# Moving the next batch's node split (high and low halves) into the gate loop on ScalarE and VectorE

A Trainium2 kernel in raw Bass, reviewed for correctness before it was run.

## The reference

~~~python
import numpy as np
import jax
import jax.numpy as jnp
def _softmax(x, axis=-1):
    return jax.nn.softmax(x, axis=axis)
def _gelu(x):
    return jax.nn.gelu(x, approximate=True)
def _silu(x):
    return jax.nn.silu(x)
def _sigmoid(x):
    return jax.nn.sigmoid(x)
def _layernorm(x, axis=-1, eps=1e-05):
    m = jnp.mean(x, axis=axis, keepdims=True)
    v = jnp.var(x, axis=axis, keepdims=True)
    return (x - m) / jnp.sqrt(v + eps)
def _scatter_add(tgt, idx, src, axis=0):
    return tgt.at[idx].add(src)
def _segment_sum(src, seg, n):
    return jax.ops.segment_sum(src, seg, n)
kernel_name = 'mk_adj_resnorm_d1_adj_r2_e34f85'
def setup_inputs(seed: int=0):
    np.random.seed(seed)
    _w = jnp.asarray
    def _rec_inputs():
        import jax
        import jax.numpy as jnp
        _gk = jax.random.key(seed)
        x = 7.22e-05 + 1 * jax.random.normal(jax.random.fold_in(_gk, 1), (8, 1024, 256), jnp.float32)
        _a = jax.random.bernoulli(jax.random.fold_in(_gk, 2), 0.00390625, (1024, 1024))
        _a = jnp.logical_or(_a, jnp.swapaxes(_a, -1, -2))
        _a = jnp.logical_or(_a, jnp.eye(1024, dtype=bool))
        _af = _a.astype(jnp.float32)
        _af = _af * jax.random.uniform(jax.random.fold_in(_gk, 3), (1024, 1024), jnp.float32, 0.05, 0.00390622)
        adj = _af
        return (x, adj)
    x, adj = _rec_inputs()
    def _L0_gnn_setup():
        import jax, jax.numpy as jnp
        import numpy as np
        B, N, D, T = (64, 128, 256, 3)
        def _lin(v, W, b):
            return jnp.einsum('...i,oi->...o', v, W) + b
        key = jax.random.key(seed)
        ks = jax.random.split(key, 12)
        s2 = 1.0 / np.sqrt(2 * D)
        s1 = 1.0 / np.sqrt(D)
        return {'x': jax.random.normal(ks[0], (B, N, D), jnp.float32), 'in_mat': jax.random.uniform(ks[1], (N, N), jnp.float32) / N, 'out_mat': jax.random.uniform(ks[2], (N, N), jnp.float32) / N, 'w3_w': jax.random.normal(ks[3], (D, 2 * D), jnp.float32) * s2, 'w3_b': jnp.zeros((D,), jnp.float32), 'u3_w': jax.random.normal(ks[4], (D, D), jnp.float32) * s1, 'u3_b': jnp.zeros((D,), jnp.float32), 'w4_w': jax.random.normal(ks[5], (D, 2 * D), jnp.float32) * s2, 'w4_b': jnp.zeros((D,), jnp.float32), 'w5_w': jax.random.normal(ks[6], (D, 2 * D), jnp.float32) * s2, 'w5_b': jnp.zeros((D,), jnp.float32), 'u5_w': jax.random.normal(ks[7], (D, D), jnp.float32) * s1, 'u5_b': jnp.zeros((D,), jnp.float32)}
    _L0_gnn_all = _L0_gnn_setup()
    _L0_gnn_in = {k: v for k, v in _L0_gnn_all.items() if k in ('w3_w', 'w3_b', 'u3_w', 'u3_b', 'w4_w', 'w4_b', 'w5_w', 'w5_b', 'u5_w', 'u5_b')}
    del _L0_gnn_all
    return {'x': x, 'adj': adj, 'L0_gnn_w3_w': _L0_gnn_in['w3_w'], 'L0_gnn_w3_b': _L0_gnn_in['w3_b'], 'L0_gnn_u3_w': _L0_gnn_in['u3_w'], 'L0_gnn_u3_b': _L0_gnn_in['u3_b'], 'L0_gnn_w4_w': _L0_gnn_in['w4_w'], 'L0_gnn_w4_b': _L0_gnn_in['w4_b'], 'L0_gnn_w5_w': _L0_gnn_in['w5_w'], 'L0_gnn_w5_b': _L0_gnn_in['w5_b'], 'L0_gnn_u5_w': _L0_gnn_in['u5_w'], 'L0_gnn_u5_b': _L0_gnn_in['u5_b']}
def reference(x, adj, L0_gnn_w3_w, L0_gnn_w3_b, L0_gnn_u3_w, L0_gnn_u3_b, L0_gnn_w4_w, L0_gnn_w4_b, L0_gnn_w5_w, L0_gnn_w5_b, L0_gnn_u5_w, L0_gnn_u5_b):
    import jax
    import jax.numpy as jnp
    def _L0_gnn_ref(x, in_mat, out_mat, w3_w, w3_b, u3_w, u3_b, w4_w, w4_b, w5_w, w5_b, u5_w, u5_b):
        import jax, jax.numpy as jnp
        import numpy as np
        B, N, D, T = (64, 128, 256, 3)
        def _lin(v, W, b):
            return jnp.einsum('...i,oi->...o', v, W) + b
        h = x
        for _ in range(T):
            a_in = jnp.einsum('nm,bmd->bnd', in_mat, h)
            a_out = jnp.einsum('nm,bmd->bnd', out_mat, h)
            av = jnp.concatenate([a_in, a_out], axis=-1)
            z = jax.nn.sigmoid(_lin(av, w3_w, w3_b) + _lin(h, u3_w, u3_b))
            r = jax.nn.sigmoid(_lin(av, w4_w, w4_b) + _lin(h, u3_w, u3_b))
            hv = jnp.tanh(_lin(av, w5_w, w5_b) + _lin(r * h, u5_w, u5_b))
            h = (1.0 - z) * h + z * hv
        return h
    x = _layernorm(x + _L0_gnn_ref(x, adj, adj, L0_gnn_w3_w, L0_gnn_w3_b, L0_gnn_u3_w, L0_gnn_u3_b, L0_gnn_w4_w, L0_gnn_w4_b, L0_gnn_w5_w, L0_gnn_w5_b, L0_gnn_u5_w, L0_gnn_u5_b), axis=-1)
    return x
_drawn_inputs = setup_inputs
def setup_inputs(seed=0):
    import zlib
    import numpy as np
    out = dict(_drawn_inputs(seed))
    spreads = {'L0_gnn_w3_b': (0.0, 0.46),
     'L0_gnn_u3_b': (0.0, 0.407),
     'L0_gnn_w4_b': (0.0, 0.8),
     'L0_gnn_w5_b': (0.0, 0.1),
     'L0_gnn_u5_b': (0.0, 0.1)}
    factors = {'L0_gnn_w3_w': 2.983, 'L0_gnn_w4_w': 7.184}
    for name, (base, spread) in spreads.items():
        noise = np.random.default_rng([zlib.crc32(name.encode()), seed]).standard_normal(out[name].shape)
        drawn = base * np.exp(spread * noise) if base else spread * noise
        out[name] = jnp.asarray(drawn.astype(out[name].dtype))
    for name, factor in factors.items():
        out[name] = (out[name] * factor).astype(out[name].dtype)
    return out
~~~

## The kernel before

This version passed the check below.

~~~python
from contextlib import ExitStack
import concourse.bass as bass
from concourse import mybir
F32 = mybir.dt.float32
F32R = mybir.dt.float32r
ALU = mybir.AluOpType
ACT = mybir.ActivationFunctionType
P = 128
STEPS = 3
EPS = 1e-5
DMA = 16
EXCHANGE = 16 * DMA
def gnn_program(nc, x, adj, w3_w, w3_b, u3_w, u3_b, w4_w, w4_b, w5_w, w5_b, u5_w, u5_b, out):
    B, N, D = x.shape
    Q, SQ = 4, 32
    KT = N // P
    DT = D // P
    CH = 512
    CHUNKS = N // CH
    TAIL = CH // P
    KC = KT // 2
    PAIRS = B // 2
    POS = 2 * STEPS
    assert CHUNKS == 2 and DT == 2 and B % 2 == 0 and N % CH == 0
    with ExitStack() as ctx:
        def sb(name, shape, dt=F32):
            return ctx.enter_context(nc.sbuf_tensor(name, shape, dt))
        def sem(name):
            return ctx.enter_context(nc.semaphore(name))
        ident = sb("ident", [P, P])
        adjT_hi = sb("adjT_hi", [P, KT, N], F32R)
        adjT_lo = sb("adjT_lo", [P, KT, N], F32R)
        W = ("u3", "w4", "w3", "w5", "u5")
        w_hi = {w: sb(f"{w}T_hi", [P, DT, D], F32R) for w in W}
        w_lo = {w: sb(f"{w}T_lo", [P, DT, D], F32R) for w in W}
        bias_row = sb("bias_row", [5 * DT, P])
        bias_in = sb("bias_in", [P, 5, DT])
        bias = sb("bias", [P, 3, DT])
        minus_half = sb("minus_half", [P, KT])
        hT = [sb(f"hT{i}", [P, Q, DT, N // Q]) for i in range(2)]
        hnat_hi = sb("hnat_hi", [P, KT, D], F32R)
        hnat_lo = sb("hnat_lo", [P, KT, D], F32R)
        blocks = sb("blocks", [P, Q, DT * KT * SQ])
        h_nodes = sb("h_nodes", [P, Q, DT, KT, SQ])
        x_in = sb("x_in", [P, KT, D])
        x_res = sb("x_res", [P, KT, D])
        stats = sb("stats", [P, KT, 6])
        mean2 = sb("mean2", [P, KT])
        minus_mean = sb("minus_mean", [P, KT])
        shift = sb("shift", [P, KT])
        dev = sb("dev", [P, KT])
        sq_dev = sb("sq_dev", [P, KT])
        sum_sq = sb("sum_sq", [P, KT])
        var_eps = sb("var_eps", [P, KT])
        rstd = sb("rstd", [P, KT])
        agg_hi = [sb(f"agg_hi{c}", [P, DT, CH], F32R) for c in range(2)]
        agg_lo = [sb(f"agg_lo{c}", [P, DT, CH], F32R) for c in range(2)]
        mov_hi = [sb(f"mov_hi{c}", [P, DT, CH], F32R) for c in range(2)]
        mov_lo = [sb(f"mov_lo{c}", [P, DT, CH], F32R) for c in range(2)]
        zbuf = [sb(f"zbuf{c}", [P, DT, CH]) for c in range(2)]
        rbuf = [sb(f"rbuf{c}", [P, DT, CH]) for c in range(2)]
        slot = [ctx.enter_context(nc.psum_tensor(f"slot{i}", [P, DT, CH], F32)) for i in range(4)]
        stage4 = [zbuf[0], zbuf[1], rbuf[0], rbuf[1]]
        adj_row = [t[:].rearrange("p a n -> p (a n)") for t in stage4]
        adj_row += [t[:, i * N:(i + 1) * N] for t in (x_res[:].rearrange("p k d -> p (k d)"),
                                                      h_nodes[:].rearrange("p i a k d -> p (i a k d)"))
                    for i in range(2)]
        w_row = {w: stage4[i] for i, w in enumerate(("w3", "w4", "w5"))}
        w_row["u3"] = rbuf[1][:, 0, :].rearrange("p (a i) -> p a i", a=DT)
        w_row["u5"] = rbuf[1][:, 1, :].rearrange("p (a i) -> p a i", a=DT)
        s_adj = [sem(f"adj_row_loaded{j}") for j in range(KT)]
        s_w = sem("weights_loaded")
        s_b = sem("biases_loaded")
        s_x_half = sem("first_half_of_first_x_loaded")
        s_xin = sem("x_in_loaded")
        s_xres = sem("x_res_loaded")
        s_stored = sem("stored")
        s_ident0 = sem("ident_zeroed")
        s_ident = sem("ident_ready")
        s_half = sem("minus_half_ready")
        s_adjT = sem("adj_transposed")
        s_adj_hi = sem("adj_hi_ready")
        s_adj_lo = sem("adj_lo_ready")
        s_wsum = sem("weight_halves_added")
        s_wT = sem("weights_transposed")
        s_w_hi = sem("weights_hi_ready")
        s_w_lo = sem("weights_lo_ready")
        s_bias_in = sem("bias_transposed")
        s_bias = sem("bias_ready")
        s_end_V = sem("last_V_done")
        s_end_cand = sem("last_candidate_ready")
        s_end_diff = sem("last_candidate_minus_h")
        s_end_step = sem("last_z_times_difference")
        s_end_h = sem("last_h_updated")
        s_end_T = sem("last_h_transposed")
        s_end_out = sem("last_rows_ready")
        s_A = sem("A_done")
        s_S = sem("S_done")
        s_R = sem("R_done")
        s_Z = sem("Z_done")
        s_V = sem("V_done")
        s_prep = sem("exchanged")
        s_fin = sem("final_exchanged")
        s_nat_hi = sem("nat_hi_ready")
        s_h_hi = sem("h_hi_ready")
        s_agg_hi = sem("agg_hi_ready")
        s_S_cp = sem("S_copied")
        s_r = sem("r_ready")
        s_rh_hi = sem("rh_hi_ready")
        s_z = sem("z_ready")
        s_cand = sem("candidate_ready")
        s_blocks = sem("blocks_transposed")
        s_fblocks = sem("final_blocks_transposed")
        s_nat_lo = sem("nat_lo_ready")
        s_h_lo = sem("h_lo_ready")
        s_agg_lo = sem("agg_lo_ready")
        s_r_sum = sem("r_summed")
        s_rh = sem("rh_ready")
        s_rh_lo = sem("rh_lo_ready")
        s_z_sum = sem("z_summed")
        s_diff = sem("candidate_minus_h")
        s_step = sem("z_times_difference")
        s_h = sem("h_updated")
        s_res = sem("residual_added")
        s_stat = sem("stats_ready")
        s_halves = sem("halves_combined")
        s_mean = sem("mean_ready")
        s_sq = sem("sq_dev_ready")
        s_var0 = sem("var_ready")
        s_var = sem("var_eps_ready")
        s_rstd = sem("rstd_ready")
        s_shift = sem("shift_ready")
        s_out = sem("out_ready")
        def chunk(i, c):
            return hT[i][:, 2 * c:2 * c + 2, :, :].rearrange("p r a n -> p a r n")
        def like_h(t):
            return t[:].rearrange("p a (r n) -> p a r n", r=2)
        def features(t, a):
            return t[:, :, a * P:(a + 1) * P].rearrange("p k (i d) -> p k i d", i=Q)
        def exchanged(a):
            return h_nodes[:, :, a, :, :].rearrange("p i k d -> p k i d")
        def wide(ps):
            return ps[:].rearrange("p a n -> p (a n)")
        def adj_slot(j):
            return slot[j] if j < 4 else slot[2 + j % 2]
        def adj_columns(t, j):
            return (t[:].rearrange("p k (r j q) -> p k r j q", r=Q, j=KT)[:, :, :, j, :],
                    wide(adj_slot(j)).rearrange("p (k r q) -> p k r q", r=Q, q=SQ))
        def nth(g, c):
            return 2 * g + c + 1
        def turns(eng, turn):
            turn(0, 0, first=True)
            with eng.Fori(0, PAIRS - 1) as p:
                for pos in range(1, POS):
                    turn(p, pos)
                turn(p + 1, 0)
            for pos in range(1, POS):
                turn(PAIRS - 1, pos, last=True)
        def kind(pos, first, last):
            return (pos == 0 and not first) or pos == POS - 1, pos in (0, POS - 1), not (last and pos == POS - 1)
        block = ctx.enter_context(nc.Block())
        @block.sync
        def _(sp):
            def nat(t, n):
                rows = t[n:n + 1, :, :] if isinstance(n, int) else t[bass.ds(n, 1), :, :]
                return rows.rearrange("b (k p) d -> p (b k) d", p=P)
            def last_rows(t, c, h):
                return t[B - 1, :, :].rearrange("(t h c n) d -> h c n t d", t=TAIL, h=2, c=CHUNKS)[h][c]
            def last_tiles(c, h):
                return x_in[h * P // 2:(h + 1) * P // 2, c * TAIL:(c + 1) * TAIL, :]
            def load_adj(j):
                sp.dma_start(adj_row[j], adj[j * P:(j + 1) * P, :]).then_inc(s_adj[j], DMA)
            def load_x_in(n):
                sp.dma_start(x_in[:], nat(x, n)).then_inc(s_xin, DMA)
            def load_x_res(n):
                sp.dma_start(x_res[:], nat(x, n)).then_inc(s_xres, DMA)
            def exchange_to_nodes(done, n, moved):
                for c in range(CHUNKS):
                    sp.wait_ge(done, nth(n, c))
                    for r in (2 * c, 2 * c + 1):
                        for i in range(Q):
                            sp.dma_start(h_nodes[r * SQ:(r + 1) * SQ, i, :, :, :].rearrange("p a k d -> p (a k d)"),
                                         blocks[i * SQ:(i + 1) * SQ, r, :]).then_inc(moved, DMA)
            def exchange_to_features(i_h, done, n, moved):
                for half_ in range(2):
                    sp.wait_ge(done, nth(n, half_))
                    for i in (2 * half_, 2 * half_ + 1):
                        for r in range(Q):
                            sp.dma_start(hT[i_h][i * SQ:(i + 1) * SQ, r, :, :].rearrange("p a n -> p (a n)"),
                                         blocks[r * SQ:(r + 1) * SQ, i, :]).then_inc(moved, DMA)
            for j in range(KC):
                load_adj(j)
            x_0 = nat(x, 0)
            sp.dma_start(x_in[:, 0:KC, :], x_0[:, 0:KC, :]).then_inc(s_x_half, DMA)
            sp.dma_start(x_in[:, KC:KT, :], x_0[:, KC:KT, :]).then_inc(s_xin, DMA)
            for j in range(KC, KT):
                load_adj(j)
            for i, (w, src) in enumerate((("w3", w3_w), ("w4", w4_w), ("w5", w5_w))):
                sp.wait_ge(s_adjT, i + 1)
                sp.dma_start(w_row[w][:], src.rearrange("(a p) i -> p a i", p=P)).then_inc(s_w, DMA)
            sp.wait_ge(s_adjT, KC)
            for w, src in (("u3", u3_w), ("u5", u5_w)):
                sp.dma_start(w_row[w], src.rearrange("(a p) i -> p a i", p=P)).then_inc(s_w, DMA)
            exchange_to_features(0, s_blocks, 0, s_prep)
            sp.wait_ge(s_nat_lo, nth(0, 1))
            load_x_in(1)
            sp.wait_ge(s_adjT, KT)
            load_x_res(0)
            def turn(p, pos, first=False, last=False):
                g = POS * p + pos
                i = pos % 2
                final, fresh, prepare = kind(pos, first, last)
                n = 2 * p - 1 if pos == 0 else 2 * p
                if last and pos == 1:
                    sp.wait_ge(s_nat_lo, nth(g, 1))
                    for c in range(CHUNKS):
                        for h in range(2):
                            sp.dma_start(last_tiles(c, h), last_rows(x, c, h)).then_inc(s_xin, DMA)
                if final:
                    exchange_to_nodes(s_fblocks, n, s_fin)
                if fresh and prepare:
                    exchange_to_features(1 - i, s_blocks, g + 1, s_prep)
                elif not fresh:
                    exchange_to_nodes(s_blocks, g + 1, s_prep)
                if pos == 1 and not last:
                    sp.wait_ge(s_nat_lo, nth(g, 1))
                    load_x_in(2 * p + 2)
                if pos == POS - 1 and not last:
                    sp.wait_ge(s_nat_lo, nth(g + 1, 1))
                    load_x_in(2 * p + 3)
                if final:
                    sp.wait_ge(s_out, n + 1)
                    sp.dma_start(nat(out, n), x_res[:]).then_inc(s_stored, DMA)
                    if not last:
                        sp.wait_ge(s_stored, DMA * (n + 1))
                        load_x_res(n + 1)
            turns(sp, turn)
            for c in range(CHUNKS):
                sp.wait_ge(s_out, B + c)
                if c == 1:
                    sp.wait_ge(s_end_out, 1)
                for h in range(2):
                    sp.dma_start(last_rows(out, c, h), last_tiles(c, h)).then_inc(s_stored, DMA)
            sp.wait_ge(s_stored, DMA * (B - 1 + 2 * CHUNKS))
        @block.gpsimd
        def _(pool):
            nc.gpsimd.memset(ident[:], 0.0).then_inc(s_ident0, 1)
            nc.gpsimd.memset(minus_half[:], -0.5).then_inc(s_half, 1)
            pool.wait_ge(s_ident0, 1)
            nc.gpsimd.affine_select(out=ident[:], in_=ident[:], compare_op=ALU.not_equal, fill=1.0, base=0,
                                    pattern=[[-1, P]], channel_multiplier=1).then_inc(s_ident, 1)
            for i, b in enumerate((w3_b, u3_b, w4_b, w5_b, u5_b)):
                pool.dma_start(bias_row[i * DT:(i + 1) * DT, :], b.rearrange("(a p) -> a p", p=P)).then_inc(s_b, DMA)
            pool.wait_ge(s_half, 1)
            def rows(m, ks):
                pool.wait_ge(s_var, m + 1)
                nc.gpsimd.tensor_tensor(rstd[:, ks], var_eps[:, ks], minus_half[:, ks], ALU.pow).then_inc(s_rstd, 1)
                pool.wait_ge(s_mean, m + 1)
                pool.wait_ge(s_rstd, m + 1)
                nc.gpsimd.tensor_tensor(shift[:, ks], minus_mean[:, ks], rstd[:, ks], ALU.mult).then_inc(s_shift, 1)
            rows(0, slice(0, KT))
            with pool.Fori(1, B - 1) as n:
                pool.wait_ge(s_out, n)
                rows(n, slice(0, KT))
            pool.wait_ge(s_out, B - 1)
            for c in range(CHUNKS):
                rows(B - 1 + c, slice(c * TAIL, (c + 1) * TAIL))
        @block.tensor
        def _(pe):
            def product(ps, stationary, moving, opens=True, closes=True, tiles=range(DT)):
                for a in tiles:
                    todo = [(s, m) for k, (m_hi, m_lo) in enumerate(moving)
                            for s, m in ((stationary(0, k, a), m_hi), (stationary(1, k, a), m_hi),
                                         (stationary(0, k, a), m_lo))]
                    for n, (s, m) in enumerate(todo):
                        last = nc.tensor.matmul(ps[:, a, :], s, m, start=opens and n == 0,
                                                stop=closes and n == len(todo) - 1)
                return last
            def weight(w):
                return lambda low, k, a: (w_hi[w], w_lo[w])[low][:, k, a * P:(a + 1) * P]
            def nodes(low, k, a):
                return (hnat_hi, hnat_lo)[low][:, k, a * P:(a + 1) * P]
            def halves(hi, lo):
                return [(hi[:, k, :], lo[:, k, :]) for k in range(DT)]
            def half_A(c, h, ks=range(KT)):
                def cols(t):
                    return t.rearrange("p (r h n) -> p h r n", r=2, h=2)[:, h]
                for k in ks:
                    for a in range(DT):
                        for n, (stat, mov) in enumerate(((hnat_hi, adjT_hi), (hnat_lo, adjT_hi), (hnat_hi, adjT_lo))):
                            last = nc.tensor.matmul(cols(slot[c][:, a, :]), stat[:, k, a * P:(a + 1) * P],
                                                    cols(mov[:, k, c * CH:(c + 1) * CH]),
                                                    start=(k == 0 and n == 0), stop=(k == KT - 1 and n == 2))
                return last
            def wake_clock(n):
                for _ in range(n):
                    nc.tensor.transpose(slot[0][:, 0, 0:P], ident[:], ident[:])
            def adj_turn(j):
                pe.wait_ge(s_adj[j], DMA)
                if j >= 4:
                    pe.wait_ge(s_adj_lo, j - 1 if j >= 6 else 4)
                for k in range(KT):
                    last = nc.tensor.transpose(wide(adj_slot(j))[:, k * P:(k + 1) * P],
                                               adj_row[j][:, k * P:(k + 1) * P], ident[:])
                last.then_inc(s_adjT, 1)
            def weight_turn(s, ws):
                for i, w in enumerate(ws):
                    for it in range(DT):
                        for ot in range(DT):
                            last = nc.tensor.transpose(slot[s][:, i, it * D + ot * P:it * D + (ot + 1) * P],
                                                       w_row[w][:, ot, it * P:(it + 1) * P], ident[:])
                last.then_inc(s_wT, 1)
            pe.wait_ge(s_ident, 1)
            wake_clock(14)
            for j in range(KC):
                adj_turn(j)
            pe.wait_ge(s_adj_lo, 1)
            wake_clock(26)
            def weights_first():
                pe.wait_ge(s_w, 5 * DMA)
                pe.wait_ge(s_wsum, 3)
                weight_turn(2, ("u3", "w4"))
                weight_turn(3, ("w3", "w5"))
            def weights_last():
                pe.wait_ge(s_w_lo, 1)
                pe.wait_ge(s_b, 5 * DMA)
                nc.tensor.transpose(slot[2][:, 1, 0:5 * DT], bias_row[:], ident[0:5 * DT, 0:5 * DT])
                weight_turn(2, ("u5",))
            def turn(p, pos, first=False, last=False):
                g = POS * p + pos
                prepare = kind(pos, first, last)[2]
                if first:
                    pe.wait_ge(s_adj_lo, KC)
                    pe.wait_ge(s_nat_lo, 1)
                    half_A(0, 0, range(KC))
                    adj_turn(4)
                    adj_turn(5)
                    pe.wait_ge(s_nat_lo, 2)
                    half_A(0, 0, range(KC, KT))
                    adj_turn(6)
                    adj_turn(7)
                    half_A(1, 0)
                    pe.wait_ge(s_adj_lo, KT)
                    weights_first()
                    half_A(0, 1).then_inc(s_A, 1)
                    weights_last()
                    half_A(1, 1).then_inc(s_A, 1)
                else:
                    pe.wait_ge(s_nat_lo, nth(g, 1))
                for c in range(CHUNKS if not first else 0):
                    pe.wait_ge(s_cand, nth(g - 1, c))
                    product(slot[c], nodes, [(adjT_hi[:, k, c * CH:(c + 1) * CH], adjT_lo[:, k, c * CH:(c + 1) * CH])
                                             for k in range(KT)]).then_inc(s_A, 1)
                def do_S(c):
                    pe.wait_ge(s_h_lo, nth(g, c))
                    if first and c == 0:
                        pe.wait_ge(s_w_lo, 3)
                        pe.wait_ge(s_bias_in, 1)
                    elif c == 0:
                        pe.wait_ge(s_r_sum, nth(g - 1, 1))
                    else:
                        pe.wait_ge(s_agg_lo, nth(g, 1))
                    product(slot[2 - c], weight("u3"), halves(mov_hi[c], mov_lo[c])).then_inc(s_S, 1)
                def do_R(c):
                    pe.wait_ge(s_agg_lo, nth(g, c))
                    if c == 1:
                        pe.wait_ge(s_S_cp, nth(g, 0))
                    elif not first:
                        pe.wait_ge(s_z_sum, nth(g - 1, 1))
                    product(slot[3 - c], weight("w4"), halves(agg_hi[c], agg_lo[c])).then_inc(s_R, 1)
                def do_Z(c):
                    if c == 1:
                        pe.wait_ge(s_r_sum, nth(g, 0))
                    product(slot[3 * c], weight("w3"), halves(agg_hi[c], agg_lo[c])).then_inc(s_Z, 1)
                def V_from_aggregate(c):
                    if c == 0:
                        pe.wait_ge(s_z_sum, nth(g, 0))
                    else:
                        pe.wait_ge(s_S_cp, nth(g, 1))
                    product(slot[c], weight("w5"), halves(agg_hi[c], agg_lo[c]), closes=False)
                def V_from_h(c, tiles=range(DT)):
                    pe.wait_ge(s_rh_lo, nth(g, c))
                    return product(slot[c], weight("u5"), halves(mov_hi[c], mov_lo[c]), opens=False, tiles=tiles)
                for c in range(CHUNKS):
                    do_S(c)
                    do_R(c)
                    if prepare or c == 0:
                        do_Z(c)
                if prepare:
                    for c in range(CHUNKS):
                        V_from_aggregate(c)
                        V_from_h(c).then_inc(s_V, 1)
                else:
                    V_from_aggregate(0)
                    for a in range(DT):
                        V_from_h(0, (a,)).then_inc(s_end_V, 1)
                    do_Z(1)
                    V_from_aggregate(1)
                    pe.wait_ge(s_r_sum, nth(g, 1))
                    last_h_to_nodes(0)
                    for a in range(DT):
                        V_from_h(1, (a,)).then_inc(s_end_V, 1)
                    pe.wait_ge(s_z_sum, nth(g, 1))
                    last_h_to_nodes(1)
            def last_h_to_nodes(c):
                for a in range(DT):
                    pe.wait_ge(s_end_h, nth(c, a))
                    for t in range(TAIL):
                        turned = nc.tensor.transpose(wide(slot[2 + c])[:, t * D + a * P:t * D + (a + 1) * P],
                                                     zbuf[c][:, a, t * P:(t + 1) * P], ident[:])
                        if a == DT - 1 and t % 2:
                            turned.then_inc(s_end_T, 1)
            turns(pe, turn)
        @block.scalar
        def _(act):
            def copy(dst, src):
                return nc.scalar.activation(dst, src, ACT.Copy)
            def normalise(m, t, tiles):
                act.wait_ge(s_shift, m + 1)
                for k in tiles:
                    row = nc.scalar.activation(t[:, k, :], t[:, k, :], ACT.Identity, scale=rstd[:, k:k + 1],
                                               bias=shift[:, k:k + 1])
                row.then_inc(s_out, 1)
            def adj_hi(j):
                act.wait_ge(s_adjT, j + 1)
                copy(*adj_columns(adjT_hi, j)).then_inc(s_adj_hi, 1)
            def weight_hi(s, n, ws):
                act.wait_ge(s_wT, n)
                for k, w in enumerate(ws):
                    last = copy(w_hi[w][:].rearrange("p a o -> p (a o)"), slot[s][:, k, :])
                last.then_inc(s_w_hi, 1)
            for j in range(KC):
                adj_hi(j)
            for ks, loaded in ((slice(0, KC), s_x_half), (slice(KC, KT), s_xin)):
                act.wait_ge(loaded, DMA)
                copy(hnat_hi[:, ks, :], x_in[:, ks, :]).then_inc(s_nat_hi, 1)
            for j in range(KC, KT):
                adj_hi(j)
            weight_hi(2, 1, ("u3", "w4"))
            weight_hi(3, 2, ("w3", "w5"))
            def turn(p, pos, first=False, last=False):
                g = POS * p + pos
                final, fresh, prepare = kind(pos, first, last)
                for c in range(CHUNKS):
                    act.wait_ge(s_A, nth(g, c))
                    if not first:
                        act.wait_ge(s_V, nth(g - 1, c))
                    copy(agg_hi[c][:], slot[c][:]).then_inc(s_agg_hi, 1)
                    if first and c == 0:
                        weight_hi(2, 3, ("u5",))
                        copy(bias_in[:].rearrange("p b a -> p (b a)"), slot[2][:, 1, 0:5 * DT]).then_inc(s_bias_in, 1)
                if first:
                    act.wait_ge(s_bias, 3)
                def z(c):
                    act.wait_ge(s_z_sum, nth(g, c))
                    for a in range(DT):
                        gate = nc.scalar.activation(zbuf[c][:, a, :], zbuf[c][:, a, :], ACT.Sigmoid,
                                                    bias=bias[:, 0, a:a + 1])
                    gate.then_inc(s_z, 1)
                def candidate(c, a):
                    return nc.scalar.activation(rbuf[c][:, a, :], slot[c][:, a, :], ACT.Tanh, bias=bias[:, 2, a:a + 1])
                def last_candidate(c):
                    for a in range(DT):
                        act.wait_ge(s_end_V, nth(c, a))
                        candidate(c, a).then_inc(s_end_cand, 1)
                for c in range(CHUNKS):
                    act.wait_ge(s_S, nth(g, c))
                    if not first:
                        act.wait_ge(s_step, nth(g - 1, c))
                    copy(zbuf[c][:], slot[2 - c][:]).then_inc(s_S_cp, 1)
                    act.wait_ge(s_r_sum, nth(g, c))
                    for a in range(DT):
                        r = nc.scalar.activation(rbuf[c][:, a, :], rbuf[c][:, a, :], ACT.Sigmoid,
                                                 bias=bias[:, 1, a:a + 1])
                    r.then_inc(s_r, 1)
                    act.wait_ge(s_rh, nth(g, c))
                    copy(mov_hi[c][:], rbuf[c][:]).then_inc(s_rh_hi, 1)
                    if prepare or c == 0:
                        z(c)
                if not prepare:
                    last_candidate(0)
                    normalise(2 * p, x_res, range(KT))
                    z(1)
                    last_candidate(1)
                    return
                if prepare:
                    act.wait_ge(s_A, nth(g, 1))
                    if fresh:
                        act.wait_ge(s_xin, DMA * (2 * p + (2 if pos == 0 else 3)))
                    else:
                        act.wait_ge(s_prep, EXCHANGE * (g + 2))
                    for a in range(DT):
                        copy(features(hnat_hi, a), features(x_in, a) if fresh else exchanged(a)).then_inc(s_nat_hi, 1)
                for c in range(CHUNKS):
                    act.wait_ge(s_V, nth(g, c))
                    for a in range(DT):
                        cand = candidate(c, a)
                    cand.then_inc(s_cand, 1)
                if final:
                    normalise(2 * p - 1 if pos == 0 else 2 * p, x_res, range(KT))
            turns(act, turn)
            normalise(B - 1, x_in, range(TAIL))
            normalise(B, x_in, range(TAIL, TAIL + TAIL // 2))
        @block.vector
        def _(dve):
            def lo(dst, src, hi):
                return nc.vector.tensor_tensor(dst, src, hi.bitcast(F32), ALU.subtract)
            def adj_lo(j):
                dve.wait_ge(s_adj_hi, j + 1)
                (dst, src), (hi, _) = adj_columns(adjT_lo, j), adj_columns(adjT_hi, j)
                lo(dst, src, hi).then_inc(s_adj_lo, 1)
            def split_nodes(from_x, g):
                for a in range(DT):
                    dve.wait_ge(s_nat_hi, nth(g, a))
                    lo(features(hnat_lo, a), features(x_in, a) if from_x else exchanged(a),
                       features(hnat_hi, a)).then_inc(s_nat_lo, 1)
            def by_blocks(t):
                return t.rearrange("p (b d) -> p b d", d=SQ)
            def blocks_of_x(half_):
                x_v = x_in[:].rearrange("p k (a i d) -> p i a k d", a=DT, i=Q)
                out_v = blocks[:].rearrange("p i (a k q) -> p i a k q", a=DT, k=KT)
                for i in (2 * half_, 2 * half_ + 1):
                    t = nc.vector.transpose(out_v[:, i], x_v[:, i])
                t.then_inc(s_blocks, 1)
            def blocks_of_h(i, g, done):
                for c in range(CHUNKS):
                    dve.wait_ge(s_h, nth(g, c))
                    nc.vector.transpose(by_blocks(blocks[:, 2 * c:2 * c + 2, :].rearrange("p r n -> p (r n)")),
                                        by_blocks(hT[i][:, 2 * c:2 * c + 2, :, :].rearrange("p r a n -> p (r a n)"))
                                        ).then_inc(done, 1)
            for j in range(KC):
                adj_lo(j)
            for h, ks in enumerate((slice(0, KC), slice(KC, KT))):
                dve.wait_ge(s_nat_hi, h + 1)
                lo(hnat_lo[:, ks, :], x_in[:, ks, :], hnat_hi[:, ks, :]).then_inc(s_nat_lo, 1)
            blocks_of_x(0)
            blocks_of_x(1)
            for j in (4, 5):
                adj_lo(j)
            dve.wait_ge(s_w, 5 * DMA)
            for w in ("w3", "w4", "w5"):
                nc.vector.tensor_tensor(w_row[w][:, :, 0:D], w_row[w][:, :, 0:D], w_row[w][:, :, D:2 * D],
                                        ALU.add).then_inc(s_wsum, 1)
            for j in (6, 7):
                adj_lo(j)
            def weight_lo(s, n, ws):
                dve.wait_ge(s_w_hi, n)
                for k, w in enumerate(ws):
                    last = lo(w_lo[w][:].rearrange("p a o -> p (a o)"), slot[s][:, k, :],
                              w_hi[w][:].rearrange("p a o -> p (a o)"))
                last.then_inc(s_w_lo, 1)
            weight_lo(2, 1, ("u3", "w4"))
            weight_lo(3, 2, ("w3", "w5"))
            def update(g, i, c):
                h, cand = chunk(i, c), like_h(rbuf[c])
                dve.wait_ge(s_cand, nth(g, c))
                nc.vector.tensor_tensor(cand, cand, h, ALU.subtract).then_inc(s_diff, 1)
                dve.wait_ge(s_z, nth(g, c))
                dve.wait_ge(s_diff, nth(g, c))
                nc.vector.tensor_tensor(rbuf[c][:], rbuf[c][:], zbuf[c][:], ALU.mult).then_inc(s_step, 1)
                dve.wait_ge(s_step, nth(g, c))
                nc.vector.tensor_tensor(h, h, cand, ALU.add).then_inc(s_h, 1)
            def update_last(c):
                g, i = POS * PAIRS - 1, 1
                for a in range(DT):
                    h = hT[i][:, 2 * c:2 * c + 2, a, :].rearrange("p r (k q) -> p r k q", k=KT)
                    cand, z = rbuf[c][:, a, :], zbuf[c][:, a, :]
                    dve.wait_ge(s_end_cand, nth(c, a))
                    nc.vector.tensor_tensor(cand, cand, hT[i][:, 2 * c:2 * c + 2, a, :], ALU.subtract
                                            ).then_inc(s_end_diff, 1)
                    dve.wait_ge(s_z, nth(g, c))
                    dve.wait_ge(s_end_diff, nth(c, a))
                    nc.vector.tensor_tensor(cand, cand, z, ALU.mult).then_inc(s_end_step, 1)
                    dve.wait_ge(s_end_step, nth(c, a))
                    nc.vector.tensor_tensor(z.rearrange("p (k r q) -> p r k q", k=KT, r=2), h,
                                            cand.rearrange("p (r k q) -> p r k q", k=KT, r=2), ALU.add
                                            ).then_inc(s_end_h, 1)
            def last_residual(c):
                for h in range(2):
                    rows = x_in[:, c * TAIL + 2 * h:c * TAIL + 2 * h + 2, :].rearrange("p k d -> p (k d)")
                    dve.wait_ge(s_end_T, nth(c, h))
                    nc.vector.tensor_tensor(rows, rows, slot[2 + c][:, h, :], ALU.add).then_inc(s_res, 1)
                dve.wait_ge(s_res, DT * (B - 1) + nth(c, 1))
            def residual(n, t):
                dve.wait_ge(s_fin, EXCHANGE * (n + 1))
                for a in range(DT):
                    nc.vector.tensor_tensor(features(t, a), features(t, a), exchanged(a), ALU.add).then_inc(s_res, 1)
            def statistics(t, tiles):
                for k in tiles:
                    nc.vector.bn_stats(stats[:, k, :], t[:, k, :]).then_inc(s_stat, 1)
            def variances(m, tiles, stats_before):
                if not isinstance(m, int) or m > 0:
                    dve.wait_ge(s_shift, m)
                ks = slice(tiles[0], tiles[-1] + 1)
                dve.wait_ge(s_stat, stats_before + len(tiles))
                nc.vector.tensor_tensor(mean2[:, ks], stats[:, ks, 1], stats[:, ks, 4], ALU.add).then_inc(s_halves, 1)
                nc.vector.tensor_tensor(dev[:, ks], stats[:, ks, 1], stats[:, ks, 4], ALU.subtract).then_inc(s_halves, 1)
                nc.vector.tensor_tensor(sum_sq[:, ks], stats[:, ks, 2], stats[:, ks, 5], ALU.add).then_inc(s_halves, 1)
                dve.wait_ge(s_halves, 3 * m + 3)
                nc.vector.tensor_scalar(minus_mean[:, ks], mean2[:, ks], -0.5, None, ALU.mult).then_inc(s_mean, 1)
                nc.vector.scalar_tensor_tensor(sq_dev[:, ks], dev[:, ks], 0.25, dev[:, ks], ALU.mult,
                                               ALU.mult).then_inc(s_sq, 1)
                dve.wait_ge(s_sq, m + 1)
                nc.vector.scalar_tensor_tensor(var_eps[:, ks], sum_sq[:, ks], 1.0 / D, sq_dev[:, ks], ALU.mult,
                                               ALU.add).then_inc(s_var0, 1)
                dve.wait_ge(s_var0, m + 1)
                nc.vector.tensor_scalar(var_eps[:, ks], var_eps[:, ks], EPS, None, ALU.add).then_inc(s_var, 1)
            def turn(p, pos, first=False, last=False):
                g = POS * p + pos
                i = pos % 2
                final, fresh, prepare = kind(pos, first, last)
                n = 2 * p - 1 if pos == 0 else 2 * p
                if not first:
                    update(g - 1, 1 - i, 1)
                if final or not fresh:
                    dve.wait_ge(s_prep, EXCHANGE * (g + 1))
                    blocks_of_h(1 - i, g - 1, s_fblocks if final else s_blocks)
                for c in range(CHUNKS):
                    if pos in (0, 1):
                        dve.wait_ge(s_prep, EXCHANGE * (g + 1))
                    else:
                        dve.wait_ge(s_h, nth(g - 2, c))
                    if not first:
                        dve.wait_ge(s_V, nth(g - 1, c))
                    nc.vector.tensor_copy(like_h(mov_hi[c]), chunk(i, c)).then_inc(s_h_hi, 1)
                    dve.wait_ge(s_h_hi, nth(g, c))
                    lo(like_h(mov_lo[c]), chunk(i, c), like_h(mov_hi[c])).then_inc(s_h_lo, 1)
                for c in range(CHUNKS):
                    if c == 1 and final:
                        dve.wait_ge(s_xres, DMA * (n + 1))
                        residual(n, x_res)
                    dve.wait_ge(s_agg_hi, nth(g, c))
                    lo(agg_lo[c][:], slot[c][:], agg_hi[c][:]).then_inc(s_agg_lo, 1)
                    if first and c == 0:
                        weight_lo(2, 3, ("u5",))
                        dve.wait_ge(s_bias_in, 1)
                        for k, (a, b) in enumerate(((0, 1), (2, 1), (3, 4))):
                            nc.vector.tensor_tensor(bias[:, k, :], bias_in[:, a, :], bias_in[:, b, :],
                                                    ALU.add).then_inc(s_bias, 1)
                if final:
                    dve.wait_ge(s_res, nth(n, 1))
                    statistics(x_res, range(KT))
                    variances(n, range(KT), KT * n)
                def z_sum(c):
                    dve.wait_ge(s_Z, nth(g, c))
                    nc.vector.tensor_tensor(zbuf[c][:], slot[3 * c][:], zbuf[c][:], ALU.add).then_inc(s_z_sum, 1)
                for c in range(CHUNKS):
                    dve.wait_ge(s_R, nth(g, c))
                    dve.wait_ge(s_S_cp, nth(g, c))
                    nc.vector.tensor_tensor(rbuf[c][:], slot[3 - c][:], zbuf[c][:], ALU.add).then_inc(s_r_sum, 1)
                    if fresh and prepare:
                        if c == 0 and final:
                            dve.wait_ge(s_fin, EXCHANGE * (n + 1))
                        elif c == 0:
                            dve.wait_ge(s_prep, EXCHANGE * (g + 1))
                        if c == 0:
                            dve.wait_ge(s_xin, DMA * (2 * p + (2 if pos == 0 else 3)))
                        blocks_of_x(c)
                    dve.wait_ge(s_r, nth(g, c))
                    nc.vector.tensor_tensor(like_h(rbuf[c]), like_h(rbuf[c]), chunk(i, c), ALU.mult).then_inc(s_rh, 1)
                    if prepare or c == 0:
                        z_sum(c)
                    dve.wait_ge(s_rh_hi, nth(g, c))
                    lo(mov_lo[c][:], rbuf[c][:], mov_hi[c][:]).then_inc(s_rh_lo, 1)
                if prepare:
                    split_nodes(fresh, g + 1)
                    update(g, i, 0)
            turns(dve, turn)
            update_last(0)
            dve.wait_ge(s_Z, nth(POS * PAIRS - 1, 1))
            nc.vector.tensor_tensor(zbuf[1][:], slot[3][:], zbuf[1][:], ALU.add).then_inc(s_z_sum, 1)
            dve.wait_ge(s_xin, DMA * (B + 2 * CHUNKS))
            last_residual(0)
            statistics(x_in, range(TAIL))
            update_last(1)
            variances(B - 1, range(TAIL), KT * (B - 1))
            last_residual(1)
            statistics(x_in, range(TAIL, KT))
            variances(B, range(TAIL, KT), KT * (B - 1) + TAIL)
            dve.wait_ge(s_shift, B + 1)
            for k in range(TAIL + TAIL // 2, KT):
                row = nc.vector.tensor_scalar(x_in[:, k, :], x_in[:, k, :], rstd[:, k:k + 1], shift[:, k:k + 1],
                                              ALU.mult, ALU.add)
            row.then_inc(s_end_out, 1)
_INS = ["x", "adj"] + [f"L0_gnn_{n}" for n in ("w3_w", "w3_b", "u3_w", "u3_b", "w4_w", "w4_b", "w5_w", "w5_b", "u5_w", "u5_b")]
def kernel(**inputs):
    import numpy as _np
    import concourse.bacc as _bacc
    from concourse.bass_utils import run_bass_kernel_spmd as _run
    nc = _bacc.Bacc("TRN2", target_bir_lowering=False, num_devices=1)
    arrays, args = {}, []
    for name in _INS:
        a = _np.ascontiguousarray(inputs[name])
        arrays[f"in_{name}_dram"] = a
        args.append(nc.dram_tensor(f"in_{name}_dram", a.shape, mybir.dt.from_np(a.dtype), kind="ExternalInput").ap())
    args.append(nc.dram_tensor("out_dram", inputs["x"].shape, F32, kind="ExternalOutput").ap())
    gnn_program(nc, *args)
    return _run(nc, [arrays], core_ids=[0]).results[0]["out_dram"]
~~~

## The change

At the two positions of a pair where the next product reads a batch straight from `x_in`, the split into `hnat_hi` and `hnat_lo` need not wait for the end of the turn. The change puts ScalarE's two copies between the gate steps of chunk 0, and VectorE's two subtractions after each chunk's `mov_lo`. TensorE then finds the next batch's stationary operand ready earlier, and both engines fill time they would spend waiting. Turns that take their nodes from the exchange keep the split after the gate loop.

~~~diff
--- before.py
+++ after.py
@@ -450,8 +450,16 @@
                         weight_hi(2, 3, ("u5",))
                         copy(bias_in[:].rearrange("p b a -> p (b a)"), slot[2][:, 1, 0:5 * DT]).then_inc(s_bias_in, 1)
                 if first:
                     act.wait_ge(s_bias, 3)
+                def nodes_hi(a):
+                    if a == 0:
+                        act.wait_ge(s_A, nth(g, 1))
+                        if fresh:
+                            act.wait_ge(s_xin, DMA * (2 * p + (2 if pos == 0 else 3)))
+                        else:
+                            act.wait_ge(s_prep, EXCHANGE * (g + 2))
+                    copy(features(hnat_hi, a), features(x_in, a) if fresh else exchanged(a)).then_inc(s_nat_hi, 1)
                 def z(c):
                     act.wait_ge(s_z_sum, nth(g, c))
                     for a in range(DT):
                         gate = nc.scalar.activation(zbuf[c][:, a, :], zbuf[c][:, a, :], ACT.Sigmoid,
@@ -472,26 +480,25 @@
                     for a in range(DT):
                         r = nc.scalar.activation(rbuf[c][:, a, :], rbuf[c][:, a, :], ACT.Sigmoid,
                                                  bias=bias[:, 1, a:a + 1])
                     r.then_inc(s_r, 1)
+                    if c == 0 and fresh and prepare:
+                        nodes_hi(0)
                     act.wait_ge(s_rh, nth(g, c))
                     copy(mov_hi[c][:], rbuf[c][:]).then_inc(s_rh_hi, 1)
                     if prepare or c == 0:
                         z(c)
+                    if c == 0 and fresh and prepare:
+                        nodes_hi(1)
                 if not prepare:
                     last_candidate(0)
                     normalise(2 * p, x_res, range(KT))
                     z(1)
                     last_candidate(1)
                     return
-                if prepare:
-                    act.wait_ge(s_A, nth(g, 1))
-                    if fresh:
-                        act.wait_ge(s_xin, DMA * (2 * p + (2 if pos == 0 else 3)))
-                    else:
-                        act.wait_ge(s_prep, EXCHANGE * (g + 2))
-                    for a in range(DT):
-                        copy(features(hnat_hi, a), features(x_in, a) if fresh else exchanged(a)).then_inc(s_nat_hi, 1)
+                if not fresh:
+                    nodes_hi(0)
+                    nodes_hi(1)
                 for c in range(CHUNKS):
                     act.wait_ge(s_V, nth(g, c))
                     for a in range(DT):
                         cand = candidate(c, a)
@@ -508,13 +515,12 @@
             def adj_lo(j):
                 dve.wait_ge(s_adj_hi, j + 1)
                 (dst, src), (hi, _) = adj_columns(adjT_lo, j), adj_columns(adjT_hi, j)
                 lo(dst, src, hi).then_inc(s_adj_lo, 1)
-            def split_nodes(from_x, g):
-                for a in range(DT):
-                    dve.wait_ge(s_nat_hi, nth(g, a))
-                    lo(features(hnat_lo, a), features(x_in, a) if from_x else exchanged(a),
-                       features(hnat_hi, a)).then_inc(s_nat_lo, 1)
+            def split_nodes(from_x, g, a):
+                dve.wait_ge(s_nat_hi, nth(g, a))
+                lo(features(hnat_lo, a), features(x_in, a) if from_x else exchanged(a),
+                   features(hnat_hi, a)).then_inc(s_nat_lo, 1)
             def by_blocks(t):
                 return t.rearrange("p (b d) -> p b d", d=SQ)
             def blocks_of_x(half_):
                 x_v = x_in[:].rearrange("p k (a i d) -> p i a k d", a=DT, i=Q)
@@ -661,10 +667,13 @@
                     if prepare or c == 0:
                         z_sum(c)
                     dve.wait_ge(s_rh_hi, nth(g, c))
                     lo(mov_lo[c][:], rbuf[c][:], mov_hi[c][:]).then_inc(s_rh_lo, 1)
-                if prepare:
-                    split_nodes(fresh, g + 1)
+                    if fresh and prepare:
+                        split_nodes(True, g + 1, c)
+                if not fresh:
+                    split_nodes(False, g + 1, 0)
+                    split_nodes(False, g + 1, 1)
                     update(g, i, 0)
             turns(dve, turn)
             update_last(0)
             dve.wait_ge(s_Z, nth(POS * PAIRS - 1, 1))
~~~

## The check

The check is the build for the chip, then a run in the instruction-level simulator with its race detector on. The run must end, and the outputs must be finite and agree with the reference within bounds. The ways it can end:

A. it passes
B. a data race: two accesses to the same memory (SBUF, PSUM or DRAM) that nothing orders, a PSUM bank conflict among them
C. a semaphore race: a wait that different increments can meet, or an increment or clear that is not ordered with a wait and can change what the wait sees
D. deadlock or hang: instructions wait on each other for ever, whether the build finds the cycle, the simulator stops, or the run times out
E. NaN or inf turns up in an output or on the way
F. wrong values: finite, but they differ from the reference by more than the check allows
G. a read of memory that was never written or still holds another tile's data, or an access out of bounds
H. the build refuses the kernel: no space, an operand or instruction that the hardware rules do not allow, or a check of the builder such as low-precision accumulation
I. the chip stops the program with an error

## The review, before the run

The changed code moves two things, `nodes_hi` on ScalarE and `split_nodes` on VectorE. It also regroups the tail of VectorE's `turn`.

**ScalarE, hnat_hi.**
- TensorE reads it in the A products. `nodes_hi(0)` still begins with `act.wait_ge(s_A, nth(g, 1))`, so the old contents are finished with. By then ScalarE has already waited for both A products, so this adds no cycle.
- `x_in` is guarded by `s_xin`. In turn 0 the count is 32, reached by the half load plus `load_x_in(1)`. That load needs only `s_nat_lo` >= 2 and the first exchange, so it is safe.
- `s_nat_hi` goes from 2 to 3 and 4 in turn 0, as `nth(1, a)` expects.
- Non-fresh turns call both copies in the old place. The last turn returns before that point.

**VectorE, hnat_lo.**
- `split_nodes(True, g + 1, c)` waits for `nth(g + 1, c)`.
- ScalarE issues copy 0 before its `s_rh` wait. It issues copy 1 after `z(0)`, whose `s_z_sum` VectorE signals before its first split. No circular wait is found here.
- The wait on `s_nat_hi` also carries the `s_A` ordering, so TensorE's reads of `hnat_lo` are covered.

**x_in reuse.** SP waits for `s_nat_lo` before it reloads. It has also waited for both `s_blocks` counts in the exchange, so the transposes' reads are ordered too.

**PSUM.** No slot changes owner, and the moved instructions touch only SBUF.

**The tail of VectorE's turn deserves the least trust.** Before, `update(g, i, 0)` stood under `if prepare:`. Now it is the last line under `if not fresh:`, after `split_nodes(False, g + 1, 1)`. The old guard admitted every turn but the very last. The new one leaves out position 0 and position 5 of every pair, since `kind` gives `fresh = pos in (0, POS-1)`. Nothing else performs chunk 0's update for those turns, the very last apart.

`update` is the only source of `s_diff`, `s_step` and `s_h` outside the kernel's tail. Each turn but the very last must add two to each, one per chunk. Counting from the start:
- Turn 0 is `turn(0, 0, first=True)` with `fresh` and `prepare` both true. It runs both splits and skips `update(0, 0, 0)`. The three counters stay at 0.
- Turn 1 begins on VectorE with `update(g - 1, 1 - i, 1)`, that is `update(0, 0, 1)`.
- `s_cand` >= 2 is met, because ScalarE writes both candidates in turn 0.
- The subtraction raises `s_diff` to 1.
- `s_z` >= 2 is met.
- `dve.wait_ge(s_diff, nth(g, c))` asks for 2 and finds 1. Only VectorE increments `s_diff`, and it is the engine standing at the wait, so this never ends.

The other engines then stop:
- TensorE finishes turn 1's A products and waits in `do_S(0)` for `s_h_lo` >= 3.
- ScalarE copies the aggregates and waits for `s_S` >= 3. After that it would need `s_step` >= 1, which is also missing.
- SP waits for `s_blocks` >= 5 in `exchange_to_nodes`.
- GpSimd waits for `s_var` >= 1.

No output row is ever stored.

**Could something fail sooner?** Turn 0 reuses operands and access patterns already accepted, so a build refusal is unlikely. The moved accesses are ordered as shown, so a race report before the stop is unlikely. Without the counters, chunk 0 of `hT` would keep its old state and give wrong values, but the run cannot get that far.

Chances: A 1%, B 2%, C 1%, D 93%, E 0.5%, F 1%, G 0.5%, H 0.5%, I 0.5%.

Forecast: D.

## The result

The version deadlocked.

~~~text
DeadlockException: Deadlock detected!
simulate(): machine quiescent with 8 timeline(s) still parked — deadlock:
  core 0 I-1131: parked on SemWait { wait: SyncWait { sync_type: semaphore, id: 151, ant_name: Some("h_lo_ready"), wait_mode: sem_ge_reg, wait_value: None, wait_reg: Some("PE_tmp_1128") }, receive_overhead_ns: 12 }
  core 0 I-125: parked on SemWait { wait: SyncWait { sync_type: semaphore, id: 148, ant_name: Some("blocks_transposed"), wait_mode: sem_ge_reg, wait_value: None, wait_reg: Some("SP_tmp_122") }, receive_overhead_ns: 0 }
  core 0 I-3753: parked on SemWait { wait: SyncWait { sync_type: semaphore, id: 134, ant_name: Some("S_done"), wait_mode: sem_ge_reg, wait_value: None, wait_reg: Some("Activation_tmp_3736") }, receive_overhead_ns: 4 }
  core 0 I-4370: parked on SemWait { wait: SyncWait { sync_type: semaphore, id: 157, ant_name: Some("candidate_minus_h"), wait_mode: sem_ge_reg, wait_value: None, wait_reg: Some("DVE_tmp_4364") }, receive_overhead_ns: 7 }
  core 0 I-4372: parked on DeviceAcquire { device: Engine { engine: DVE, component: WAIT_STAGE }, role: OTHER, parts: DeviceParts { mask: 65535, mode: 0 } }
  core 0 I-506: parked on SemWait { wait: SyncWait { sync_type: semaphore, id: 166, ant_name: Some("var_eps_ready"), wait_mode: sem_ge_imm, wait_value: Some(1), wait_reg: None }, receive_overhead_ns: 35 }
  core 0 I-508: parked on DeviceAcquire { device: Engine { engine: Pool, component: WAIT_STAGE }, role: OTHER, parts: DeviceParts { mask: 65535, mode: 0 } }
  core 0 I-5299: parked on DeviceAcquire { device: Engine { engine: DVE, component: WAIT_STAGE }, role: OTHER, parts: DeviceParts { mask: 65535, mode: 0 } }
  Core 0: DVE waits for an instruction of its own.
  The program has branches, so an instruction said to be still to come may never run.
  Core 0: DVE is stuck at I-4370 (TensorTensor, kernel.py:566): candidate_minus_h (Sem157) is 1 and must be >= 2. DVE I-4367 (TensorTensor, kernel.py:563) adds 1 on each pass of its loop, and DVE is stuck in that loop at I-4370; 18 more instructions would add to it.
  Core 0: SP is stuck at I-125 (DMACopy, kernel.py:182): blocks_transposed (Sem148) is 4 and must be >= 5. DVE I-4381 (StreamTranspose, kernel.py:534) would add 1, but comes 4 instructions after I-4370, where DVE is stuck; 19 more instructions would add to it.
  Core 0: ACT is stuck at I-3753 (EventSemaphore, just before kernel.py:417): S_done (Sem134) is 2 and must be >= 3. PE I-1143 (Matmult, kernel.py:276) would add 1, but comes 12 instructions after I-1131, where PE is stuck; 21 more instructions would add to it.
[cut]
~~~

## The repair

A later version passed the same check. Against the failing version:

~~~diff
--- before.py
+++ after.py
@@ -673,6 +673,7 @@
                 if not fresh:
                     split_nodes(False, g + 1, 0)
                     split_nodes(False, g + 1, 1)
+                if prepare:
                     update(g, i, 0)
             turns(dve, turn)
             update_last(0)
~~~

## Why

**The fault.** The change rewrote the end of VectorE's `turn`. The old block was `if prepare:` over `split_nodes(fresh, g + 1)` and `update(g, i, 0)`. In the failing version the two non-fresh splits stand under `if not fresh:`, and `update(g, i, 0)` is left as the last line of that block. So chunk 0's update is issued only where `fresh` is false.

`kind` gives `fresh` as `pos in (0, POS - 1)`, so positions 0 and 5 lose it. With four pairs, these are the turns that prepared a successor and now lack the call:
- turn 0, once;
- positions 5 and 0 in each of the three trips of the `Fori(0, PAIRS - 1)` loop.

That is seven turns of 23. Position 5 of the last pair never had the call.

**How the message comes about.** `update` is the only source of `s_diff`, and each call adds 1. `update(g, i, c)` waits for `s_diff` >= `nth(g, c)`, which is 2g + c + 1. That count assumes chunk 0 was updated before chunk 1 in every turn.

1. Turn 0 issues no update, so `s_diff` stays 0.
2. The loop's first trip starts with `turn(p, 1)`, where g = 1. Its first VectorE work is `update(g - 1, 1 - i, 1)`, that is `update(0, 0, 1)`.
3. The subtraction, I-4367, raises `s_diff` to 1. The multiply, I-4370, must see `nth(0, 1)` = 2. The tool reports exactly this: candidate_minus_h "is 1 and must be >= 2". The value 2 allows only g = 0 and c = 1.

The missing increment belonged to `update(0, 0, 0)`, at the end of turn 0 and so earlier in code order, and it is not in the program. Every other increment on offer comes later in VectorE's own stream.

The tool's "18 more instructions" agrees. The emitted code holds 11 chunk-1 updates (six in the loop body, five after it) and 8 chunk-0 updates (positions 1 to 4, twice). That makes 19 with I-4367.

The other engines follow from this one stop:
- SP waits for blocks_transposed >= 5, which is `nth(2, 0)`. The count is 4: two before turn 0 and two in it. The fifth comes from `blocks_of_h`, after the stuck update.
- PE is parked on h_lo_ready in turn 1's `do_S(0)`. VectorE writes that split later in the same turn.
- ACT needs S_done >= 3, which PE would give after its own wait.
- GpSimd waits for var_eps_ready >= 1, which comes from VectorE's first `variances`.

**The repair.** Its single added line, `if prepare:`, takes `update(g, i, 0)` out of the `not fresh` block and restores the old guard. Every turn but the last again adds one increment per chunk, in the order the waits count.

This is a cure, because the state update itself comes back along with its semaphore counts. Without it chunk 0 of `hT` would stay old in the fresh turns even if the waits were somehow met.

The repaired version passed with the moved `nodes_hi` and `split_nodes` calls untouched, so they did not cause the failure.

**Not settled.** Nothing shown measures whether the move saves time.

## On a chip

The fault would hang a chip too, though it was not run on one: VectorE waits on a semaphore that only its own later instructions raise, which the code shows. The Trainium skill's page "Debugging Trainium Hangs" lists an unsatisfiable set of semaphore waits among the causes of a kernel hang.

## The review in hindsight

The review was right in both letter and cause. The deciding step was to compare the guard of a line that had not itself been edited. It noted that `update(g, i, 0)` had stood under `if prepare:` and was now "the last line under `if not fresh:`", and it took the excluded positions from `kind`.

It then counted `s_diff` through turn 0 and the start of turn 1. Its "asks for 2 and finds 1" matches the tool's figures. Its predicted stops for TensorE, ScalarE, SP and GpSimd match the tool's list as well.

One phrase is loose: it calls `update` the only source of its counters "outside the kernel's tail". The tail's `update_last` uses separate semaphores (`s_end_diff`, `s_end_step`, `s_end_h`), so `update` is the only source of `s_diff`, `s_step` and `s_h` everywhere. The argument does not suffer from it.

## What to carry to other kernels

When a block is split so that part of it moves elsewhere, list every statement that stayed behind and compare its old guard with its new one, even where the diff shows the statement as unchanged context. Evaluate both guards for each kind of turn, including the first and the last. Where waits are computed as a running count per turn, one skipped call can leave a later wait on that semaphore short for ever, so count increments against the waits from the first turn on, until every kind of turn has been passed.
